# A change to a kernel

A Trainium2 kernel in raw Bass. Each change is traced through the code before it is run; then its result is given, and at the end why.

## The inputs

The reference program's inputs, by name, type and shape:

~~~text
x: float32 [12500, 32]
src: int32 [200000]
dst: int32 [200000]
edge_attr3_2x32: float32 [200000, 2, 32]
edge_attr_4: float32 [200000, 4]
edge_attr_8: float32 [200000, 8]
L0_gnn_W1: float32 [32, 32]
L0_gnn_b1: float32 [32]
L0_gnn_W2s: float32 [32, 64]
L0_gnn_b2s: float32 [64]
L0_gnn_W2d: float32 [32, 64]
L0_gnn_b2d: float32 [64]
L0_gnn_attn: float32 [1, 2, 32]
L2_gnn_W1: float32 [8, 64]
L2_gnn_b1: float32 [64]
L2_gnn_W2: float32 [64, 64]
L2_gnn_b2: float32 [64]
L2_gnn_W3: float32 [64, 256]
L2_gnn_b3: float32 [256]
L2_gnn_Ws: float32 [8, 8]
L2_gnn_Wv: float32 [8, 8]
L3_gnn_w: float32 [4, 32, 32]
L3_gnn_fc_w: float32 [1, 64]
L3_gnn_fc_b: float32 [1]
L3_gnn_bias: float32 [32]
~~~

## The kernel

This version passes the check below. Parts that the changes do not touch are left out, as marked.

~~~python
import concourse.bass as bass
from concourse import mybir
from contextlib import ExitStack
F32 = mybir.dt.float32
I32 = mybir.dt.int32
BF16 = mybir.dt.bfloat16
ALU = mybir.AluOpType
# ... lines 8 to 15 stand in the diff
NP = 128
NB = -(-NODES // NP)
TAIL = NODES - (NB - 1) * NP
NPAD = NB * NP
GR = 4
GROUPS = CH // GR
BIG = 1.0e30
HEADS0, HEADS3 = 2, 4
ATT = HEADS3 * FEAT
ATT_SUMS = ATT + HEADS3
ATT_ROW = ATT_SUMS + HEADS3
class Chain:
    def __init__(self, eng, sem):
        self.eng, self.sem, self.n = eng, sem, 0
    def link(self, ins):
        self.n += 1
        return ins.then_inc(self.sem, 1)
    def mark(self, ins):
        self.link(ins)
        return self.n
    def until(self, n):
        self.eng.wait_ge(self.sem, n)
    def join(self):
        self.eng.wait_ge(self.sem, self.n)
    def step(self, ins):
        self.link(ins)
        self.join()
    def restart(self):
        if self.n:
            self.join()
            self.eng.sem_clear(self.sem)
            self.n = 0
class Kernel:
    def __init__(self, nc, stack):
        self.nc, self.stack, self.sems, self.used, self.owned = nc, stack, {}, [], 0
    def sem(self, name):
        if name not in self.sems:
            self.sems[name] = self.stack.enter_context(self.nc.semaphore(name))
        if name not in self.used:
            self.used.append(name)
        return self.sems[name]
    def own(self, name):
        self.owned += 1
        return self.stack.enter_context(self.nc.semaphore(f"{name}_{self.owned}"))
    def recycle(self):
        names, self.used = self.used, []
        with self.nc.Block() as block:
            @block.sync
            def _(sp):
                for name in names:
                    sp.sem_clear(self.sems[name])
    def wait(self, eng, who, sem, value):
        if isinstance(value, int):
            if value > 0:
                eng.wait_ge(sem, value)
            return
        eng.wait_ge(sem, value)
        eng.sem_inc(self.sem("tick_" + who), 1)
def pairs(eng, body, first=0, end=PAIRS, ahead=False):
    if first == 0:
        body(0)
        first = 1
    with eng.Fori(first, end - ahead) as i:
        body(i)
    if ahead:
        body(end - 1)
def known_ge(t, n):
    return isinstance(t, int) and t >= n
def first_chunk(t):
    return isinstance(t, int) and t == 0
def first_pair(t):
    return isinstance(t, int) and t < 2
def cols(t):
    return bass.ds(t * CH, CH)
def build(nc, A, out):
    top = ExitStack()
    with top:
        K = Kernel(nc, top)
        names = {}
        def once(name):
            names[name] = names.get(name, 0) + 1
            return name if names[name] == 1 else f"{name}_{names[name]}"
        def sb(stack, name, shape, dt=F32):
            return stack.enter_context(nc.sbuf_tensor(once(name), shape, dt))
        def ps(stack, name, shape, dt=F32):
            return stack.enter_context(nc.psum_tensor(once(name), shape, dt))
        def dram(name, shape, dt=F32):
            return nc.dram_tensor(name, shape, dt, kind="Internal").ap()
        x = sb(top, "x", [NP, NB, FEAT])
        h = sb(top, "h", [NP, NB, FEAT])
        ident = sb(top, "ident", [128, 128])
        identb = sb(top, "identb", [128, 128], BF16)
        ones = sb(top, "ones", [128, 128])
        before = sb(top, "before", [128, 128])
        iota_row = sb(top, "iota_row", [128, 128], BF16)
        pbase = sb(top, "pbase", [128, 1])
        node_of = sb(top, "node_of", [NP, NB])
        zbias = sb(top, "zbias", [NP, 128])
        zeros = sb(top, "zeros", [EP, 784])
        src_i = sb(top, "src_i", [EP, COLS], I32)
        dst_i = sb(top, "dst_i", [EP, COLS], I32)
        last_dst = sb(top, "last_dst", [NP, NB], I32)
        has_dst = sb(top, "has_dst", [NP, NB])
        first_dst = sb(top, "first_dst", [NP, NB], I32)
        first_src = sb(top, "first_src", [NP, NB], I32)
        last_src = sb(top, "last_src", [NP, NB], I32)
        has_src = sb(top, "has_src", [NP, NB])
        base_src = sb(top, "base_src", [NP, NB])
        tab_s0 = dram("tab_s0", (NPAD, 64))
        tab_d0 = dram("tab_d0", (NPAD, 64))
        tab_h = dram("tab_h", (NPAD, FEAT))
        tab_h3 = dram("tab_h3", (NPAD, FEAT + HEADS3))
        tab_a3 = dram("tab_a3", (NPAD, HEADS3))
        en_rows = dram("en_rows", (EDGES, 64))
        ev_rows = dram("ev_rows", (EDGES + NPAD, 64))
        own_rows = dram("own_rows", (EDGES + NPAD, HEADS3))
        sums = dram("sums", (EDGES, FEAT))
        sums3 = dram("sums3", (EDGES, ATT_ROW))
        by_src = dram("by_src", (EDGES, 2), I32)
        def edge_rows(ap):
            if len(ap.shape) == 1:
                return ap.rearrange("(p c) -> p c", p=EP)
            if len(ap.shape) == 2:
                return ap.rearrange("(p c) f -> p c f", p=EP)
            return ap.rearrange("(p c) h f -> p c h f", p=EP)
        def node_rows(ap):
            return ap.rearrange("(b l) f -> l b f", l=NP)
        with ExitStack() as st:
            iota_i = sb(st, "iota_i", [128, 128], I32)
            pbase_i = sb(st, "pbase_i", [128, 1], I32)
            node_i = sb(st, "node_i", [NP, NB], I32)
            loaded, made, iotas = K.sem("loaded"), K.sem("made"), K.sem("iotas")
            chain_v, chain_p = K.sem("chain_v"), K.sem("chain_p")
            zeroed = K.sem("zeroed")
            block = st.enter_context(nc.Block())
            @block.sync
            def _(sp):
                sp.dma_start(src_i[:, :], edge_rows(A["src"])).then_inc(loaded, 16)
                sp.dma_start(dst_i[:, :], edge_rows(A["dst"])).then_inc(loaded, 16)
                full = (NB - 1) * NP
                sp.dma_start(x[:, 0:NB - 1, :], A["x"][0:full, :].rearrange("(b l) f -> l b f", l=NP)).then_inc(loaded, 16)
                sp.wait_ge(zeroed, 1)
                sp.dma_start(x[0:TAIL, NB - 1, :], A["x"][full:NODES, :]).then_inc(loaded, 16)
                sp.wait_ge(loaded, 64)
            @block.gpsimd
            def _(pool):
                c = Chain(pool, chain_p)
                nc.gpsimd.iota(iota_i[:, :], [[1, 128]], base=0, channel_multiplier=0).then_inc(iotas, 1)
                nc.gpsimd.iota(pbase_i[:, :], [[0, 1]], base=0, channel_multiplier=COLS).then_inc(iotas, 1)
                nc.gpsimd.iota(node_i[:, :], [[NP, NB]], base=0, channel_multiplier=1).then_inc(iotas, 1)
                c.link(nc.gpsimd.memset(ident[:, :], 0.0))
                c.step(nc.gpsimd.memset(before[:, :], 0.0))
                nc.gpsimd.affine_select(out=ident[:, :], in_=ident[:, :], compare_op=ALU.not_equal, fill=1.0,
                                        base=0, pattern=[[-1, 128]], channel_multiplier=1).then_inc(made, 1)
                nc.gpsimd.affine_select(out=before[:, :], in_=before[:, :], compare_op=ALU.is_ge, fill=1.0,
                                        base=0, pattern=[[-1, 128]], channel_multiplier=1).then_inc(made, 1)
                c.restart()
            @block.vector
            def _(dve):
                nc.vector.memset(zeros[:, :], 0.0)
                nc.vector.memset(x[:, NB - 1, :], 0.0).then_inc(zeroed, 1)
                nc.vector.memset(zbias[:, :], 0.0)
                nc.vector.memset(ones[:, :], 1.0)
                dve.wait_ge(iotas, 3)
                nc.vector.tensor_copy(node_of[:, :], node_i[:, :])
                nc.vector.tensor_copy(iota_row[:, :], iota_i[:, :])
                nc.vector.tensor_copy(pbase[:, :], pbase_i[:, :])
                dve.wait_ge(made, 2)
                nc.vector.tensor_copy(identb[:, :], ident[:, :])
        K.recycle()
        class EdgeMasks:
            def __init__(self, name, first_keys, last_keys):
                self.first_keys, self.last_keys = first_keys, last_keys
                self.cont = sb(top, "cont_" + name, [EP, COLS])
                self.endrow = sb(top, "endrow_" + name, [EP, 1], I32)
                self.fwd_row = sb(top, "fwd_row_" + name, [128, EP])
                self.fwd_all = sb(top, "fwd_all_" + name, [128, EP])
            def scratch(self, st, ends=None):
                self.ends = ends
                self.first_seg = ends.first_seg if ends else sb(st, "first_seg", [EP, COLS])
                self.key = sb(st, "key", [EP, COLS])
                self.nxt_i = sb(st, "nxt_i", [EP, 1], I32)
# ... lines 198 to 488 left out
        class Spread:
            def __init__(self, st, width, table, masks):
                self.masks = masks
                self.width, self.whole, self.table = width, table, edge_rows(table[0:EDGES, :])
# ... lines 493 to 553 left out
                @block.scalar
                def _(act):
                    act.wait_ge(shifted, 1)
                    nc.scalar.activation(e[:, :, :], e[:, :, :], ACT.Exp).then_inc(exped, 1)
                @block.vector
                def _(dve):
                    c = Chain(dve, chain_v)
                    def totals(r, flags, op0, op1):
                        for j in range(n_heads):
                            c.link(nc.vector.tensor_tensor_scan(run[:, j, :], flags[:, 0:COLS], e[:, j, :], -BIG if op1 == ALU.max else 0.0, op0, op1))
                        c.join()
                        for j in range(n_heads):
                            c.link(nc.vector.tensor_tensor_scan(tot[:, j, ::-1], flags[:, 1:COLS + 1][:, ::-1], run[:, j, ::-1], -BIG if op1 == ALU.max else 0.0, op0, ALU.max))
                        c.join()
                        dve.sem_inc(tot_done, 1)
                        dve.wait_ge(turned, r + 1)
                        comb = ALU.add if op1 == ALU.max else ALU.mult
                        c.link(nc.vector.tensor_tensor(edge_t[:, 0, :], turn[:, 0, 0:EP], flags_t[:, 0, :], comb))
                        c.link(nc.vector.tensor_tensor(edge_t[:, 1, :], turn[:, 1, 0:EP], flags_t[:, 1, :], comb))
                        none = -BIG if op1 == ALU.max else 0.0
                        c.link(nc.vector.memset(carry_t[:, 0, 0:1], none))
                        c.step(nc.vector.memset(carry_t[:, 1, EP:EP + 1], none))
                        c.link(nc.vector.tensor_tensor_scan(carry_t[:, 0, 1:EP + 1], flags_t[:, 2, :], edge_t[:, 0, :], none, comb, op1))
                        c.step(nc.vector.tensor_tensor_scan(carry_t[:, 1, 0:EP][:, ::-1], flags_t[:, 3, ::-1], edge_t[:, 1, ::-1], none, comb, op1))
                        dve.sem_inc(scanned, 1)
                        dve.wait_ge(backed, r + 1)
                        c.step(nc.vector.tensor_copy(carry[:, :, :], back[:, :, 0:n_heads]))
                        for side, member in enumerate((neg_first, neg_last) if op1 == ALU.max else (dst_ends.first_seg, dst_ends.last_seg)):
                            for j in range(n_heads):
                                c.link(nc.vector.scalar_tensor_tensor(tot[:, j, :], member[:, :], carry[:, side, j:j + 1], tot[:, j, :], comb, op1))
                            c.join()
                    flag_rows = (by_dst.fwd_row, dst_ends.bwd_row, by_dst.fwd_all, dst_ends.bwd_all)
                    for src_mask, dst_mask in ((by_dst.cont, neg_cont), (dst_ends.first_seg, neg_first), (dst_ends.last_seg, neg_last)):
                        c.link(nc.vector.tensor_scalar(dst_mask[:, 0:COLS], src_mask[:, :], BIG, -BIG, ALU.mult, ALU.add))
                    c.link(nc.vector.tensor_copy(same[:, 0:COLS], by_dst.cont[:, :]))
                    c.link(nc.vector.memset(neg_cont[:, COLS:], -BIG))
                    c.link(nc.vector.memset(same[:, COLS:], 0.0))
                    for n, row in enumerate(flag_rows):
                        c.link(nc.vector.tensor_scalar(flags_t[:, n, :], row[0:n_heads, :], BIG, -BIG, ALU.mult, ALU.add))
                    c.join()
                    totals(0, neg_cont, ALU.add, ALU.max)
                    nc.vector.tensor_tensor(e[:, :, :], e[:, :, :], tot[:, :, :], ALU.subtract).then_inc(shifted, 1)
                    for n, row in enumerate(flag_rows):
                        c.link(nc.vector.tensor_copy(flags_t[:, n, :], row[0:n_heads, :]))
                    c.join()
                    dve.wait_ge(exped, 1)
                    totals(1, same, ALU.mult, ALU.add)
                    c.step(nc.vector.tensor_scalar(tot[:, :, :], tot[:, :, :], floor, None, ALU.max))
                    c.step(nc.vector.reciprocal(run[:, :, :], tot[:, :, :]))
                    c.step(nc.vector.tensor_tensor(e[:, :, :], e[:, :, :], run[:, :, :], ALU.mult))
                    c.restart()
            K.recycle()
        def load(pairs_):
            loaded = K.sem("loaded")
            with nc.Block() as block:
                @block.sync
                def _(sp):
                    for target, source in pairs_:
                        sp.dma_start(target, source, allow_slow_non_contiguous=True).then_inc(loaded, 16)
                    sp.wait_ge(loaded, 16 * len(pairs_))
            K.recycle()
        def on_all(ap, n=NP):
            return ap.unsqueeze(0).to_broadcast([n, ap.shape[0]])
        ends_stack = ExitStack()
        dst_ends = SegmentEnds(ends_stack)
        e0 = ExitStack()
        alpha = sb(e0, "alpha", [EP, HEADS0, COLS])
        lo_s = sb(e0, "lo_s", [EP, COLS], BF16)
        hi_s = sb(e0, "hi_s", [EP, COLS], BF16)
        fd_stack = ExitStack()
        f_d = sb(fd_stack, "f_d", [NP, NB, 64])
        with ExitStack() as st:
            w = sb(st, "w_sd", [FEAT, 128])
            bias = sb(st, "b_sd", [NP, 128])
            f_s = sb(st, "f_s", [NP, NB, 64])
            load([(w[:, 0:64], A["L0_gnn_W2s"]), (w[:, 64:128], A["L0_gnn_W2d"]),
                  (bias[:, 0:64], on_all(A["L0_gnn_b2s"])), (bias[:, 64:128], on_all(A["L0_gnn_b2d"]))])
            def project(c, at, product):
                for half, f in enumerate((f_s, f_d)):
                    side = slice(64 * half, 64 * half + 64)
                    c.link(nc.vector.tensor_tensor(f[:, at, :], product[:, :, side], bias[:, side].unsqueeze(1).to_broadcast([NP, SET, 64]), ALU.add))
            node_stage(lambda c, at: None, project, 128, h, w[:, :], normal="before",
                       stores=lambda at: [(node_rows(tab_s0)[:, at, :], f_s[:, at, :]), (node_rows(tab_d0)[:, at, :], f_d[:, at, :])])
        FILL = 6272
        PIECES = COLS * 64 // FILL + COLS * HEADS3 // FILL
        EARLY = 12
        with ExitStack() as st:
            lo_d = sb(st, "lo_d", [EP, COLS], BF16)
            hi_d = sb(st, "hi_d", [EP, COLS], BF16)
            bits = sb(st, "bits", [EP, COLS], I32)
            attn = sb(st, "attn", [EP, 64])
            idx = [sb(st, f"idx{k}", [EP, CH], I32) for k in range(2)]
            en = [sb(st, f"en{k}", [EP, CH, 64]) for k in range(2)]
            en_back = [sb(st, f"en_back{k}", [EP, CH, 64]) for k in range(2)]
            zw = sb(st, "zw", [EP, CH, 64])
            hot_lo = [sb(st, f"hot_lo{k}", [EP, CH, 128], BF16) for k in range(2)]
            hot_hi = [sb(st, f"hot_hi{k}", [EP, CH, NB], BF16) for k in range(2)]
            counts = sb(st, "counts", [NP, NB])
            block_tot = sb(st, "block_tot", [NP, NB])
            start_of = sb(st, "start_of", [NP, NB])
            end_f = sb(st, "end_f", [NP, NB])
            cnt_ps = [ps(st, f"cnt_ps{k}", [NP, NB]) for k in range(2)]
            tot_ps = ps(st, "tot_ps", [NP, NB])
            pre_ps = ps(st, "pre_ps", [NP, NB])
            ev = Spread(st, 64, ev_rows, by_dst)
            by_dst.scratch(st, dst_ends)
            idx_in = [K.sem(f"idx_in{k}") for k in range(2)]
            gathered = [K.own(f"gathered{k}") for k in range(2)]
            placed = K.own("placed")
            stored = [K.sem(f"stored{k}") for k in range(2)]
            back_in = [K.sem(f"back_in{k}") for k in range(2)]
            cleared, scored, hots, counted, copied, summed, starts, chain_v, loaded = (
                K.sem(n) for n in ("cleared", "scored", "hots", "counted", "copied", "summed", "starts", "chain_v", "loaded"))
            block = st.enter_context(nc.Block())
            src_rows = edge_rows(A["src"])
            @block.sync
            def _(sp):
                sp.dma_start(attn[:, :], on_all(A["L0_gnn_attn"].rearrange("a h f -> (a h f)"), EP)).then_inc(loaded, 16)
                for k in range(2):
                    sp.dma_start(idx[k][:, :], src_rows[:, cols(k)]).then_inc(idx_in[k], 16)
                by_dst.load(sp)
                def body(i):
                    for k in range(2):
                        t = 2 * i + k
                        K.wait(sp, "sp", gathered[k], (i + 1) * (16 * CH))
                        sp.dma_start(edge_rows(en_rows)[:, cols(t), :], en[k][:, :, :]).then_inc(stored[k], 16)
                        if not known_ge(t, 2 * PAIRS - 2):
                            sp.dma_start(idx[k][:, :], src_rows[:, cols(t + 2)]).then_inc(idx_in[k], 16)
                pairs(sp, body, ahead=True)
                for k in range(2):
                    sp.wait_ge(stored[k], 16 * PAIRS)
            @block.gpsimd
            def _(pool):
                def body(i):
                    for k in range(2):
                        K.wait(pool, "pool", idx_in[k], i * 16 + 16)
                        K.wait(pool, "pool", stored[k], i * 16)
                        for g in range(CH):
                            pool.indirect_dma_start(en[k][:, g, :], None, tab_s0,
                                                    bass.IndirectOffsetOnAxis(ap=idx[k][:, g:g + 1], axis=0)).then_inc(gathered[k], 16)
                pairs(pool, body, end=EARLY)
                pool.wait_ge(cleared, 16 * PIECES)
                pool.wait_ge(starts, 1)
                ev.place(pool, lambda b: f_d[:, b, :], first_dst, tab_d0, dst_i[:, 0:1], placed)
                pairs(pool, body, first=EARLY)
            @block.scalar
            def _(act):
                zeroed_pieces = 0
                def bring(t, k, i):
                    K.wait(act, "act", scored, t - 1)
                    K.wait(act, "act", stored[k], i * 16 + 16)
                    act.dma_start(en_back[k][:, :, :], edge_rows(en_rows)[:, cols(t), :]).then_inc(back_in[k], 16)
                    ev.load(act, t, k)
                for k in range(2):
                    act.wait_ge(idx_in[k], 16)
                for table, width in ((ev_rows, 64), (own_rows, HEADS3)):
                    filled = edge_rows(table[0:EDGES, :]).rearrange("p c f -> p (c f)")
                    for n in range(COLS * width // FILL):
                        act.dma_start(filled[:, n * FILL:(n + 1) * FILL].rearrange("p (n r) -> p n r", r=zeros.shape[1]),
                                      zeros[:, :].unsqueeze(1).to_broadcast([EP, FILL // zeros.shape[1], zeros.shape[1]])).then_inc(cleared, 16)
                        zeroed_pieces += 1
                        act.wait_ge(cleared, 16 * zeroed_pieces)
                act.wait_ge(placed, ev.PLACED)
                bring(0, 0, 0)
                bring(1, 1, 0)
                ev.lay(act, 0, 0, 0)
                def body(i):
# ... lines 721 to 745 left out
            def _(dve):
# ... lines 747 to 760 left out
                def prefix(q, first, last, has, base):
# ... lines 762 to 775 left out
                    c.step(nc.vector.scalar_tensor_tensor(start_of[:, :], start_of[:, :], -float(EDGES), has[:, :], ALU.add, ALU.mult))
                    c.step(nc.vector.tensor_scalar(start_of[:, :], start_of[:, :], float(EDGES), None, ALU.add))
# ... lines 778 to 1048 left out
        agg = sb(top, "agg", [NP, NB, FEAT])
# ... lines 1050 to 1080 left out
        a_src = sb(top, "a_src", [NP, NB, HEADS3])
        first_key = sb(top, "first_key", [EP, 1], I32)
# ... lines 1083 to 1674 left out
def kernel(**inputs):
# ... lines 1676 to 1681 left out
    for name in _INS:
        a = _np.ascontiguousarray(inputs[name])
        if a.shape[0] == REAL_EDGES:
            rest = [(0, EDGES - REAL_EDGES)] + [(0, 0)] * (a.ndim - 1)
# ... lines 1686 to 1692 left out
~~~

## The check

Each version is built for the chip and then run in the instruction-level simulator with its race detector on. The run must end, and the outputs must be finite and agree with the reference within bounds. A version can fail by a data race, a semaphore race, a deadlock, NaN or inf, wrong values, a read of memory that it has not written, or a refusal by the build. The simulator fills memory that was never written with NaN and refuses most reads of bytes that still belong to an earlier tile.

## Change 1, to the kernel above

~~~diff
--- before.py
+++ after.py
@@ -8,8 +8,8 @@
 ACT = mybir.ActivationFunctionType
 AX = mybir.AxisListType
 NODES, REAL_EDGES, FEAT = 12500, 200000, 32
-EP = 128
-EDGES = EP * 1568
+EP = 126
+EDGES = EP * 1600
 COLS = EDGES // EP
 CH = 16
 PAIRS = COLS // (2 * CH)
~~~

### Trace

1. The diff has one hunk with two altered lines.
   - `EP = 128` becomes `EP = 126`. Every `[EP, ...]` buffer, every `edge_rows` view and every `0:EP` slice loses two partitions or columns.
   - `EDGES = EP * 1568` becomes `EP * 1600`. It sets the DRAM tables, `COLS`, `PAIRS`, the padding in `kernel`, and `PIECES`. No semaphore is added.

2. Derived constants. `EDGES` = 126·1600 = 201600 (was 200704), which covers REAL_EDGES = 200000 with 1600 rows of padding (was 704). `COLS` = 1600 (was 1568). `PAIRS` = 1600 // 32 = 50 exactly (was 49), so 100 chunks of 16 cover all columns. `GROUPS` = 4, unchanged. NB = 98 and NPAD = 12544 depend only on NODES. The chunk division is clean.

3. Does the pair loop keep its counts? In `sp`, body(0) waits `gathered[k]` for 16·16 = 256, a middle trip i=25 for 6656, and body(49) for 12800. The pool body issues 16 gathers per chunk, each adding 16, so trip 49 brings 50·256 = 12800. `known_ge(t, 2 * PAIRS - 2)` stops the index prefetch at t = 98 and 99. Initial loads plus trips 0 to 48 give 50 increments of `idx_in[k]`, or 800, and the last pool wait is 49·16 + 16 = 800. The final `sp.wait_ge(stored[k], 16 * PAIRS)` wants 800 and gets 50 stores. It closes.

4. Does a 126-partition DMA break the 16 increment? The Trainium skill's DMA page has the engine count as a divisor not above 16, here 14 for an outer dim of 126 on both sides, and HWDGE writes the remaining increments itself. A full wait of 16 therefore still means landed. The two small gathers per partition count are SWDGE, which posts all 16. Closed.

5. Do the printed operands agree in partitions? `attn` is broadcast with `EP`. The flags use `row[0:n_heads, :]` of `[128, EP]` tensors against `turn[:, 0, 0:EP]`, and `carry_t` uses `EP + 1`. `pbase` and `iota_row` remain 128 partitions high; their uses against EP-high operands lie in omitted lines. Nothing printed mismatches.

6. Space. A float array over COLS grows by 128 bytes per partition, and `e`, `tot` and `run` with two heads by 256 each. The total cannot be formed because the Spread and SegmentEnds buffers are omitted. No finding.

7. Next the literal that does not follow `COLS`: `FILL = 6272`, with `PIECES = COLS * 64 // FILL + COLS * HEADS3 // FILL`. Formerly 1568·64 = 100352 = 16·6272 and 1568·4 = 6272 = 1·6272, both exact. Now 1600·64 = 102400, and 102400 // 6272 = 16 with 2048 floats left. Also 1600·4 = 6400, and 6400 // 6272 = 1 with 128 floats left.

8. Does the wait hang on this? The ACT loop `for n in range(COLS * width // FILL)` issues 16 + 1 = 17 clears, and `pool.wait_ge(cleared, 16 * PIECES)` asks 272. They agree, so no deadlock; the shortage is silent.

9. Which bytes stay unwritten? Clear n = 0 covers floats 0..6271 of each partition's run, n = 8 covers 50176..56447, and n = 15 covers 94080..100351. Floats 100352..102399 of `ev_rows` are missed: 2048 / 64 = 32 rows per partition, columns 1568..1599. In `own_rows`, 128 / 4 = 32 rows, the same columns. That is 126·32 = 4032 rows per table, including real edges in every partition before the padding.

10. Does something else write them? `ev.place` takes `first_dst`, a row index per node, shape `[NP, NB]`: at most 12544 node rows, scattered over 201600. Most of the 4032 tail rows receive none. The tables are `kind="Internal"`, so nothing from outside fills them; they hold NaN.

11. Are they read? `Spread` sets `self.table = edge_rows(table[0:EDGES, :])`, and `ev.load(act, t, k)` runs per chunk. Chunks t = 98 and 99 are columns 1568..1599, exactly the missed ones. The body of `load` is omitted, but the clearing of the whole table and `act.wait_ge(placed, ev.PLACED)` before `bring` show that the table is what it carries. Spreading sparse rows over a segment needs zeros between them; NaN survives a multiply by zero and an add, so the edge scores and then Exp and the sums would become NaN if the run got that far.

12. Ranking. The certain fault on every schedule is the short clear, with NaN values arising in the last pair. A refusal by the build from an omitted 128-high operand or from space would come earlier but has no printed support. The forecast is NaN in the run.

Verdict before the run: it produces NaN or inf (chance of passing: 4 in 100).

### Result

The version produced NaN or inf.

~~~text
NonfiniteError: ev_rows has 120704 nan elements, 93.5515873015873%
~~~

## Trying a fix

Steps 7 to 11 hold: 120704 NaN elements at 93.55% imply 129024 elements, one 126·16·64 chunk of `ev_rows`, likely t = 98. `FILL` must divide both runs and be a multiple of the `zeros` width. Deriving both from `COLS` supplies this and also clears the tail of `own_rows`.

~~~diff
--- before.py
+++ after.py
@@ -112,5 +112,5 @@
         node_of = sb(top, "node_of", [NP, NB])
         zbias = sb(top, "zbias", [NP, 128])
-        zeros = sb(top, "zeros", [EP, 784])
+        zeros = sb(top, "zeros", [EP, COLS // 2])
         src_i = sb(top, "src_i", [EP, COLS], I32)
         dst_i = sb(top, "dst_i", [EP, COLS], I32)
@@ -635,5 +635,5 @@
             node_stage(lambda c, at: None, project, 128, h, w[:, :], normal="before",
                        stores=lambda at: [(node_rows(tab_s0)[:, at, :], f_s[:, at, :]), (node_rows(tab_d0)[:, at, :], f_d[:, at, :])])
-        FILL = 6272
+        FILL = 4 * COLS
         PIECES = COLS * 64 // FILL + COLS * HEADS3 // FILL
         EARLY = 12
~~~

`FILL` becomes 6400 and `zeros` 800 wide, so each clear is 8 rows of 800. 102400 / 6400 = 16 and 6400 / 6400 = 1: both tables are covered, and 17 clears still match `PIECES`. `zeros` grows by 64 bytes per partition. The remaining risk is a later fault that the NaN hid: a left-out literal tied to 784 or 1568, or a left-out use of 128 partitions. A pass is somewhat more likely than not. Chance of passing: 66 in 100.

The patched version passed the check.

The patched version passes: both tables are now cleared in full by 17 pieces, and `EP = 126` with 1600 columns stands. It was not run on a chip. The patch cures the fault and gives up nothing of the change, at 64 more bytes per partition for `zeros`. The forecast's worry about left-out uses of 784, 1568 or 128 partitions did not come true in this check. The two hunks were tested only together.

## Why change 1 failed

The deciding rule, that memory never written is NaN, is the check's; the shortfall is the code's arithmetic, a floor division by a literal that silently drops its remainder. Before the change 1568·64 = 16·6272 and 1568·4 = 6272, and 6272 = 8·784, so every division was exact. A chip (not run) would load whatever those DRAM bytes held as spread data, so it is exposed too; what those bytes would hold is not known here.

The trace in hindsight. The forecast was right. Steps 7, 9 and 11 decided it, and they hold. Step 10's expectation that most tail rows stay unwritten is borne out by one chunk: 1886 of its 2016 rows are NaN, and the other 130 were written, likely by `ev.place`. Step 11 rested on the omitted body of `load`; the message bears out that the table is read, though the run stopped at `ev_rows`, so the later Exp and sums were not seen. The pass settles the doubts of steps 5 and 6: no refusal over space or partitions arose at `EP = 126`. The same short clear of `own_rows` is absent from the patched version.

To carry over. When a change alters a size such as `COLS`, recompute every floor division by a literal block size such as `FILL` that clears or covers a table, and check that the remainder is zero or is covered by a shorter last piece; a wait count derived from the same quotient will not reveal the gap.
